# A change to a kernel

A Trainium2 kernel in raw Bass. Each change is traced through the code before it is run; then its result is given, and at the end why.

## The inputs

From the reference program:

~~~python
kernel_name = 'mk_metaformer_d1_conv_nchw256_r2_008c9d'
~~~

The reference program's inputs, by name, type and shape:

~~~text
x: float32 [4, 128, 32, 32]
L0_conv_qkv_cmp_w: float32 [128, 384]
L0_conv_qkv_cmp_b: float32 [384]
L0_conv_qkv_slc_w: float32 [128, 384]
L0_conv_qkv_slc_b: float32 [384]
L0_conv_cmpk_w1: float32 [2048, 256]
L0_conv_cmpk_b1: float32 [256]
L0_conv_cmpk_w2: float32 [256, 128]
L0_conv_cmpk_b2: float32 [128]
L0_conv_cmpv_w1: float32 [2048, 256]
L0_conv_cmpv_b1: float32 [256]
L0_conv_cmpv_w2: float32 [256, 128]
L0_conv_cmpv_b2: float32 [128]
L0_conv_pos_embed: float32 [1, 16, 128]
L0_conv_win_qkv_w: float32 [128, 384]
L0_conv_win_qkv_b: float32 [384]
L0_conv_win_proj_w: float32 [128, 128]
L0_conv_win_proj_b: float32 [128]
L0_conv_win_bias_table: float32 [169, 4]
L0_conv_proj_cmp_w: float32 [128, 128]
L0_conv_proj_cmp_b: float32 [128]
L0_conv_proj_slc_w: float32 [128, 128]
L0_conv_proj_slc_b: float32 [128]
L0_conv_gate_w1: float32 [128, 32]
L0_conv_gate_b1: float32 [32]
L0_conv_gate_w2: float32 [32, 3]
L0_conv_gate_b2: float32 [3]
L0_ffn_Wr: float32 [128, 8]
L0_ffn_br: float32 [8]
L0_ffn_ln_g: float32 [8, 128]
L0_ffn_ln_b: float32 [8, 128]
L0_ffn_W1: float32 [8, 128, 512]
L0_ffn_b1: float32 [8, 512]
L0_ffn_W2: float32 [8, 512, 128]
L0_ffn_b2: float32 [8, 128]
~~~

## The kernel

This version passes the check below. Parts that the changes do not touch are left out, as marked.

~~~python
import concourse.bass as bass
from concourse import mybir
import itertools
import math
from contextlib import ExitStack
F32 = mybir.dt.float32
U32 = mybir.dt.uint32
ALU = mybir.AluOpType
ACT = mybir.ActivationFunctionType
AX = mybir.AxisListType
B, C, H, W = 4, 128, 32, 32
N = H * W
NT = N // 128
HT = NT // 2
HEADS, HD = 4, 32
# ... lines 16 to 23 left out
WS = 7
GRID = 5
WTOK = WS * WS
# ... lines 27 to 31 left out
NWIN = GRID * GRID
NVW = (NWIN + 7) // 8
NPAIR = (NWIN + 1) // 2
NGRP = (NPAIR + 1) // 2
# ... lines 36 to 41 left out
NRING = 3
PSLOT = 6
O_LAG = 6
PW_LAG, OW_LAG = 2, 3
# ... lines 46 to 48 left out
WPARTS = [(0, 10), (10, 10), (20, 5)]
ROW = C + 2
SPLIT = 3
# ... lines 52 to 97 left out
def psum_plan():
# ... lines 99 to 119 left out
    for b in range(B):
# ... lines 121 to 134 left out
        for g in range(W_EARLY, NGRP + OW_LAG):
# ... lines 136 to 141 left out
            if 0 <= g - OW_LAG < NGRP:
                extra(f"OW{g - OW_LAG}@{b}")
            if g == SEL_STEP:
                put(2, f"sel@{b}")
        for t in range(NT + F_LAG):
# ... lines 147 to 171 left out
            if t == TAB_AT and b == SPLIT:
# ... lines 173 to 214 left out
def pair_rows(p):
    return 64 * (len(windows_of(p)) - 1) + WTOK
def group_shape(g):
    return HEADS * len(pairs_of(g)), pair_rows(2 * g)
def windows_of(p):
    return [w for w in (2 * p, 2 * p + 1) if w < NWIN]
def head_at(g, i, h):
    return ((h // 2 * len(pairs_of(g)) + i) * 2 + h % 2) * WTOK
def build(nc, x, wqkv_c, wqkv_s, wqkv_w, w1k, w1v, w2k, w2v, gate_w1, gate_w2, projs, wr, fw1, fw2, fb1,
          fgb, fb2, bias_tab, cols_d, rows_d, ident_d, bias_d, before_d, pad_d, xs_d, z_d, t_d, out):
    plan, fills = psum_plan()
    with ExitStack() as ctx:
        def sb(name, shape, dt=F32):
            return ctx.enter_context(nc.sbuf_tensor(name, shape, dt))
        def sem(name):
            return ctx.enter_context(nc.semaphore(name))
# ... lines 231 to 244 left out
        before = sb("before", [128, 128])
        ones = sb("ones", [128, 128])
        wbias = sb("wbias", [128, 2, 2, 2 * WTOK])
# ... lines 248 to 253 left out
        def col(name, p0=0, p1=128):
            return cols[p0:p1, COL[name]:COL[name] + 1]
# ... lines 256 to 260 left out
        xhatT = sb("xhatT", [128, H, W])
        xblk = sb("xblk", [128, NBLK, NPOS])
        xwin = sb("xwin", [128, NWIN, WPAD])
# ... lines 264 to 269 left out
        owT = sb("owT", [128, N])
# ... lines 271 to 277 left out
        r_vw = sb("r_vw", [128, NWIN * C])
        vw = r_vw[0:WTOK, :].rearrange("p (w c) -> p w c", w=NWIN)
        pos_rows = r_vw[:, 0:2 * C]
        b1k = sb("b1k", [128, 2])
        kbdw = sb("kbdw", [128, 2, NWIN * WTOK])
        kbd = sb("kbd", [128, 2, 256])
        qwT = sb("qwT", [128, NWIN * WTOK])
# ... lines 285 to 289 left out
        R = sb("R", [128, 6192])
        PT = R[:, 0:2 * HEADS * PSLOT * 128].rearrange("p (a h n) -> p a h n", a=2, h=HEADS)
# ... lines 292 to 296 left out
        WIN = 2 * HEADS * WTOK
# ... lines 298 to 305 left out
        wx_room = sb("wx_room", [128, WROOM * W1X])
        xrow_room = sb("xrow_room", [128, XROOM * ROW])
        g_cmp, g_win = wx_room[:, 0:N], wx_room[:, N:2 * N]
# ... lines 309 to 383 left out
        bank_full = [sem(f"bank_full{i}") for i in range(8)]
        bank_read = [sem(f"bank_read{i}") for i in range(8)]
        const_in, proj_in, wk_in, wv_in = sem("const_in"), sem("proj_in"), sem("wk_in"), sem("wv_in")
        w2_in, win_in, tail_in, ffn_in = sem("w2_in"), sem("win_in"), sem("tail_in"), sem("ffn_in")
        bias_in = sem("bias_in")
        x_in, out_done = sem("x_in"), [sem(f"out_done{i}") for i in range(2)]
        zeroed, bq_ready = sem("zeroed"), sem("bq_ready")
        var_ready, rstd_ready = sem("var_ready"), sem("rstd_ready")
        xhat_tok_ready, xblk_ready = sem("xhat_tok_ready"), sem("xblk_ready")
        xwin_ready = sem("xwin_ready")
        hk_ready = sem("hk_ready")
        gate_exp_ready, gates_ready, rzs_ready = sem("gate_exp_ready"), sem("gates_ready"), sem("rzs_ready")
        max_ready, prob_ready = sem("max_ready"), sem("prob_ready")
        wscore_half = sem("wscore_half")
        impcol_ready, sel_ready, xg_in = sem("impcol_ready"), sem("sel_ready"), sem("xg_in")
        xg_ready = sem("xg_ready")
# ... lines 400 to 405 stand in the diff
        t_ready, t_stored = sem("t_ready"), sem("t_stored")
        pay_ready, pay2_ready, scattered = sem("pay_ready"), sem("pay2_ready"), sem("scattered")
        dve_done = sem("dve_done")
        table_step, tail_ready, table_in = sem("table_step"), sem("tail_ready"), sem("table_in")
        tab_columns = sem("tab_columns")
        pad_in, t_in = sem("pad_in"), sem("t_in")
        xrow_in = [sem(f"xrow_in{i}") for i in range(XRING)]
        wx_ready = sem("wx_ready")
        y_out = [sem(f"y_out{i}") for i in range(XRING)]
        y_ready = sem("y_ready")
        zz_in = [[sem(f"zz_in{i}{j}") for j in range(2)] for i in range(2)]
        sum_half, sum_ready, dest_ready = sem("sum_half"), sem("sum_ready"), sem("dest_ready")
        def bank(name):
            k = plan[name][0]
            return ps[:, 512 * k:512 * k + 512]
        def filled(name):
            k, n = plan[name]
            return bank_full[k], n + 1
        def copied(name):
            k, n = plan[name]
            return bank_read[k], n + 2
        def full_sem(name):
            return bank_full[plan[name][0]]
        def read_sem(name):
            return bank_read[plan[name][0]]
        def two_banks(name):
            k = plan[name][0]
            return ps[:, 512 * k:512 * k + 1024].rearrange("p (a n) -> p a n", a=2)
# ... lines 434 to 439 stand in the diff
            return y_out[n % XRING], 16 * (n // XRING + 1)
        def last_of_batch(b):
            return b in (SPLIT - 1, B - 1)
        def wparts(dst, i):
            w0, nw = WPARTS[i]
            return dst[..., w0 * WTOK:(w0 + nw) * WTOK], nw * WTOK
        block = ctx.enter_context(nc.Block())
        @block.sync
        def _(sp):
# ... lines 449 to 455 left out
            for j in range(2):
                for i in range(2):
                    sp.dma_start(wbias[64 * j:64 * j + WTOK, :, i, :], bias_tab.rearrange("r (a n) -> r a n", a=2))\
# ... lines 459 to 469 left out
            sp.wait_ge(*filled("xt1@0"))
            sp.dma_start(x_sb[:, :], x[1, :, :]).then_inc(x_in, 16)
            for b in range(B):
                if b + 2 < B:
                    sp.wait_ge(*filled(f"xt1@{b + 1}"))
# ... lines 475 to 477 left out
                sp.nop(nofuse=True)
# ... lines 479 to 481 left out
                if b + 2 == B:
# ... lines 483 to 490 left out
                    sp.wait_ge(*filled(f"xt1@{b + 1}"))
# ... lines 492 to 500 left out
            def rows_written(q):
                if q:
                    sp.wait_ge(pad_in, 16 * (1 + E))
                sp.wait_ge(scattered, 16 * 2 * NT * (B if q else SPLIT))
# ... lines 505 to 511 left out
            def load_sums(b):
                done = NDONE if b < SPLIT else NALL
                for n in range(done - XRING, done):
                    sp.wait_ge(*row_stored(n))
                if b >= 2:
                    sp.wait_ge(*filled(f"out1@{b - 2}"))
# ... lines 518 to 524 left out
            sp.wait_ge(*filled(f"SW{NGRP - 1}@{B - 1}"))
            for n in range(NALL):
# ... lines 527 to 531 left out
                if n == STEP_OS + XRING:
                    sp.wait_ge(*filled(f"Os1@{B - 1}"))
# ... lines 534 to 541 left out
        def _(pool):
            gp = nc.gpsimd
            gp.memset(minus_half[:, :], -0.5)
            gp.memset(euler[:, :], math.e)
            gp.memset(ones[:, :], 1.0).then_inc(zeroed, 1)
            gp.memset(xwin[:, :, :], 0.0).then_inc(zeroed, 1)
            gp.memset(gw2_sb[:, :], 0.0).then_inc(zeroed, 1)
            gp.memset(wbias[:, :, :, :], 0.0).then_inc(zeroed, 1)
# ... lines 550 to 553 left out
            gp.memset(kbd[:, :, :], 0.0).then_inc(zeroed, 1)
            def inverse_root(k):
                pool.wait_ge(var_ready, k + 1)
                gp.tensor_tensor(rstd[:, :], vpe[:, :], minus_half[:, :], ALU.pow).then_inc(rstd_ready, 1)
            def second_inverse_root(k, b):
                inverse_root(k)
                pool.wait_ge(rstd_ready, k + 1)
                gp.tensor_tensor(var2[:, 0, :], rstd[:, :], mv[:, :, 1], ALU.mult).then_inc(rstd2_step, 1)
                pool.wait_ge(rstd2_step, 5 * b + 1)
                gp.tensor_tensor(var2[:, 1, :], var2[:, 0, :], rstd[:, :], ALU.mult).then_inc(rstd2_step, 1)
                pool.wait_ge(rstd2_step, 5 * b + 2)
                gp.tensor_scalar(var2[:, 0, :], var2[:, 1, :], EPS_T, None, ALU.add).then_inc(rstd2_step, 1)
                pool.wait_ge(rstd2_step, 5 * b + 3)
                gp.tensor_tensor(rstd2[:, :], var2[:, 0, :], minus_half[:, :], ALU.pow).then_inc(rstd2_step, 1)
                pool.wait_ge(rstd2_step, 5 * b + 4)
                gp.tensor_tensor(var2[:, 1, :], rstd2[:, :], rstd[:, :], ALU.mult).then_inc(rstd2_step, 1)
            def windows_of_image(h):
                pool.wait_ge(*copied(f"xh0@{h}"))
                pool.wait_ge(*copied(f"xh1@{h}"))
                if h > 0:
                    pool.wait_ge(*filled(f"vw{NVW - 1}@{h - 1}"))
                    pool.wait_ge(*filled(f"qw{len(WPARTS) - 1}@{h - 1}"))
                pool.nop(nofuse=True)
                for wr in range(GRID):
                    nr = min(WS, H - WS * wr)
                    for wc, nw in ((0, GRID - 1), (GRID - 1, 1)):
                        ncol = WS if wc == 0 else W - WS * wc
                        last = gp.tensor_copy(
                            xwin[:, GRID * wr + wc:GRID * wr + wc + nw, 0:WTOK].rearrange("p w (r c) -> p w r c", r=WS)[:, :, 0:nr, 0:ncol],
                            xhatT[:, WS * wr:WS * wr + nr, WS * wc:WS * wc + nw * ncol].rearrange("p r (w c) -> p w r c", w=nw))
                last.then_inc(xwin_ready, 1)
            def blocks_of_image(h):
# ... lines 586 to 588 left out
                for br in range(H // KS):
                    last = gp.tensor_copy(
# ... lines 591 to 593 left out
            def windows(b):
                for g in range(NGRP + 1):
                    if g < NGRP:
                        n, np_ = group_shape(g)
                        pool.wait_ge(wmax_ready, b * NGRP + g + 1)
                        v = tw[g % 3][0:np_, 0:n * WTOK].rearrange("p (a m) -> p a m", m=WTOK)
                        gp.tensor_tensor(v, v, nmw[0:np_, g % 3, 0:n].unsqueeze(2).to_broadcast([np_, n, WTOK]),
                                         ALU.add).then_inc(wsub_ready, 1)
                    if g >= 1:
                        n, np_ = group_shape(g - 1)
                        k = (g - 1) % 3
                        pool.wait_ge(wrz_ready, b * NGRP + g)
                        v = ew[k][0:np_, 0:n * WTOK].rearrange("p (a m) -> p a m", m=WTOK)
                        gp.tensor_tensor(v, v, rZw[0:np_, k, 0:n].unsqueeze(2).to_broadcast([np_, n, WTOK]),
                                         ALU.mult).then_inc(wprob_ready, 1)
                    if g in (3, 4):
                        pool.wait_ge(sel_ready, b + 1)
                        pool.nop(nofuse=True)
                        n = (NSEL - SEL_SP) // 2
                        for i in range(SEL_SP + n * (g - 3), SEL_SP + n * (g - 2)):
# ... lines 614 to 619 stand in the diff
                    if k:
                        pool.wait_ge(pay_ready, b + 1)
                    pool.nop(nofuse=True)
                gp.indirect_dma_start(xs_d, bass.IndirectOffsetOnAxis(pos[:, NT * k + t:NT * k + t + 1], 0),
                                      pay[:, k, t, :], None).then_inc(scattered, 16)
            def scatter_rows(b):
                sent = rows_ahead(b)
                for i in range((2 * NT - sent) // 2):
                    if b + 1 < SPLIT:
# ... lines 629 to 634 stand in the diff
                n = k - Y_LAG
                if not 0 <= n < NALL:
                    return
                pool.wait_ge(y_ready, n + 1)
                pool.nop(nofuse=True)
                gp.indirect_dma_start(z_d, bass.IndirectOffsetOnAxis(xrow(n)[:, C + 1:C + 2].bitcast(U32), 0),
                                      yrow(n), None).then_inc(y_out[n % XRING], 16)
            def second_pay(b):
                pool.wait_ge(xn_ready, 2 * b + 2)
                gp.tensor_copy(pay[:, 1, :, 0:C], pay[:, 0, :, 0:C]).then_inc(pay2_ready, 1)
            def second_weight(b):
                pool.wait_ge(ldif_ready, b + 1)
                gp.tensor_tensor(ldif[:, 1, :], euler[:, :], ldif[:, 0, :], ALU.pow).then_inc(lexp_ready, 1)
# ... lines 648 to 650 left out
            for b in range(B):
                h, prev = b + 1, b - 1
                if h < B:
                    inverse_root(2 * b + 1)
                if prev >= 0:
                    for j in range(rows_ahead(prev)):
                        scatter_row(prev, j // NT, j % NT)
                windows(b)
                if h < B:
                    windows_of_image(h)
                    blocks_of_image(h)
                if prev >= 0:
                    scatter_rows(prev)
                if h < B:
                    second_inverse_root(2 * b + 2, b)
            for k in range(STEP_OS + 1):
                expert_step(k)
            second_inverse_root(2 * B - 1, B - 1)
            for k in range(STEP_OS + 1, STEP_RK + 1):
                expert_step(k)
                if k == STEP_TT - 1:
                    second_pay(B - 1)
                if k == STEP_RT:
# ... lines 674 to 681 left out
        def _(act):
            sc = nc.scalar
            def copy_out(name, dst, src=None, bias=None, scale=1.0):
                act.wait_ge(*filled(name))
                src = bank(name) if src is None else src
                if bias is None:
                    ins = sc.activation(dst, src, ACT.Copy)
                else:
                    ins = sc.activation(dst, src, ACT.Identity, bias=bias, scale=scale)
                ins.then_inc(read_sem(name), 1)
# ... lines 692 to 695 left out
            def block_keys(h, i):
                copy_out(f"kc{i}@{h}", kcT[:, 16 * i:16 * i + 16, :].rearrange("p r c -> p (r c)"), bias=col("bk_c"))
            def block_values(h, i):
                copy_out(f"vc{i}@{h}", vcT[:, 16 * i:16 * i + 16, :].rearrange("p r c -> p (r c)"), bias=col("bv_c"))
            def queries(name, dst, i, which):
                copy_out(name, dst[:, 512 * i:512 * i + 512], bias=bq_scaled[:, which:which + 1], scale=SCALE)
            def router_input(b, i):
                copy_out(f"tt{i}@{b}", xtT[:, 512 * i:512 * i + 512])
            def window_queries(b, i):
                dst, n = wparts(qwT, i)
                copy_out(f"qw{i}@{b}", dst, bank(f"qw{i}@{b}")[:, 0:n], bias=col("bq_w"))
            def window_values(b, g):
                name = f"vw{g}@{b}"
                act.wait_ge(*filled(name))
                for j in range(2):
                    n = len(range(8 * g + j, min(8 * g + 8, NWIN), 2))
                    if n:
                        last = sc.activation(vw[:, 8 * g + j:min(8 * g + 8, NWIN):2, :],
                                             bank(name)[WPAD * j:WPAD * j + WTOK, 0:n * C].rearrange("p (w c) -> p w c", c=C), ACT.Copy)
                last.then_inc(read_sem(name), 1)
            def window_keys(h, i):
                name = f"kw{i}@{h}"
                act.wait_ge(*filled(name))
                for k, (mask, bias) in enumerate((("even", "bk_we"), ("odd", "bk_wo"))):
                    dst, n = wparts(kbdw[:, k, :], i)
                    last = sc.activation(dst, bank(name)[:, 0:n], ACT.Identity, bias=col(bias), scale=col(mask))
                last.then_inc(read_sem(name), 1)
            def key_blocks(h):
                name = f"k2@{h}"
                act.wait_ge(*filled(name))
                act.wait_ge(zeroed, 5)
                for k, (mask, bias) in enumerate((("even", "b2ke"), ("odd", "b2ko"))):
                    last = sc.activation(kbd[:, k, 0:NB], bank(name)[:, 0:NB], ACT.Identity, bias=col(bias), scale=col(mask))
                last.then_inc(read_sem(name), 1)
            def hidden_from_bank(name, dst, biases):
                act.wait_ge(*filled(name))
                for a in range(2):
                    last = sc.activation(dst[:, a, :], bank(name)[:, NB * a:NB * a + NB], ACT.Gelu, bias=biases[a])
                last.then_inc(read_sem(name), 1)
            def hidden_keys_in_place(h):
                act.wait_ge(*copied(f"mk@{h}"))
                for a in range(2):
                    last = sc.activation(hk[:, a, :], hk[:, a, :], ACT.Gelu, bias=b1k[:, a:a + 1])
                last.then_inc(hk_ready, 1)
            def gate_hidden(h):
                name = f"gh@{h}"
                act.wait_ge(*filled(name))
                sc.activation(gh[:, 0:QTOK], bank(name)[:, 0:QTOK], ACT.Gelu, bias=col("gate_b1")).then_inc(read_sem(name), 1)
            def gate_exp(h):
                act.wait_ge(*copied(f"gv@{h}"))
                sc.activation(ge[:, :, :], ge[:, :, :], ACT.Exp, scale=-1.0).then_inc(gate_exp_ready, 1)
            def exps(b, s, t, m):
                act.wait_ge(max_ready, b * 2 * NT + (NT if s == "s" else 0) + t + 1)
                for h in range(HEADS):
                    name = f"S{s}{t}{'ab'[h // 2]}@{b}"
                    total = Z[:, t % NRING, h:h + 1] if s == "c" else Zs[:, t, h:h + 1]
                    last = sc.activation(Pb[t % NRING][:, h, 0:m], bank(name)[:, (h % 2) * m:(h % 2) * m + m], ACT.Exp,
                                         bias=nmx[:, t % NRING, h:h + 1], accum_out=total)
                    if h % 2:
                        last.then_inc(read_sem(name), 1)
            def second_chunk(b, s, t, m1):
                name = f"T{s}{t}b@{b}"
                act.wait_ge(*filled(name))
                dst = PT[0:m1, 1, :, 128 * (t % PSLOT):128 * (t % PSLOT) + 128]
                src = bank(name)[0:m1, :].rearrange("p (h n) -> p h n", h=HEADS)
                if s == "c":
                    sc.activation(dst, src, ACT.Copy, accum_out=impacc[0:m1, 1, t:t + 1]).then_inc(read_sem(name), 1)
                else:
                    sc.activation(dst, src, ACT.Copy).then_inc(read_sem(name), 1)
            def second_pay(b):
                act.wait_ge(xn_ready, 2 * b + 2)
                sc.activation(pay[:, 1, :, 0:C], pay[:, 0, :, 0:C], ACT.Copy).then_inc(pay2_ready, 1)
            def second_weight(b):
                act.wait_ge(ldif_ready, b + 1)
                sc.activation(ldif[:, 1, :], ldif[:, 0, :], ACT.Exp).then_inc(lexp_ready, 1)
            def opening():
# ... lines 772 to 784 left out
                hidden_from_bank("mv@0", hv, [col(f"b1v{a}") for a in range(2)])
                key_blocks(0)
                gate_exp(0)
            def gates_by_channels(b, which, dst):
                for i in range(2):
                    copy_out(f"{which}{i}@{b}", dst[:, 512 * i:512 * i + 512])
# ... lines 791 to 795 left out
            def compressed_tiles(b):
                h, prev = b + 1, b - 1
                for t in range(NT + F_LAG):
# ... lines 799 to 837 left out
                            for i in range(2):
                                block_keys(h, i)
                        gates_by_rows(b)
                    if t == 9 and h < B:
                        for i in range(2):
                            block_values(h, i)
                    if t == 10:
# ... lines 845 to 850 stand in the diff
                    if g < NGRP:
                        n, np_ = group_shape(g)
                        act.wait_ge(wsub_ready, b * NGRP + g + 1)
                        sc.activation(ew[g % 3][0:np_, 0:n * WTOK], tw[g % 3][0:np_, 0:n * WTOK], ACT.Exp)\
                          .then_inc(wexp_ready, 1)
                    if 0 <= g - PW_LAG < NGRP:
                        for p in pairs_of(g - PW_LAG):
                            np_ = pair_rows(p)
                            name = f"PW{p}@{b}"
                            act.wait_ge(*filled(name))
# ... lines 861 to 866 stand in the diff
                h = b + 1
                for t in range(NT + F_LAG):
                    if t < NT:
                        exps(b, "s", t, 256)
                    if 0 <= t - C_LAG < NT:
                        second_chunk(b, "s", t - C_LAG, 128)
                    if t == T_LAG - 1:
# ... lines 874 to 876 left out
                    if t == NT and h < B:
                        hidden_keys_in_place(h)
                        hidden_from_bank(f"mv@{h}", hv, [col(f"b1v{a}") for a in range(2)])
                        gate_hidden(h)
                    if t == NT + 1:
                        selected_scales(b, 1)
                    if t == NT + 1 and h < B:
                        key_blocks(h)
                    if t == NT + 2 and h < B:
                        for i in range(2):
                            queries(f"qc{i}@{h}", qT, i, 0)
# ... lines 888 to 893 stand in the diff
                        expert_step(t - STEP_AT)
            def expert_weights(n):
                if n == NTILE[0]:
                    act.wait_ge(*copied("tb1"))
                e = act.value_load(tab_i[0:1, 0, n:n + 1], min_val=0, max_val=E - 1)
                if n >= WRING:
                    act.wait_ge(*copied(f"fh{n - WRING + H_LAG}"))
                sc.activation(wx(n), fw_sb[:, bass.ds(e, 1), 0:W1X].rearrange("p a n -> p (a n)"), ACT.Copy)\
                  .then_inc(wx_ready, 1)
            def expert_step(k):
# ... lines 904 to 908 left out
                act.wait_ge(*filled(f"fh{k}"))
                if n >= 4:
                    act.wait_ge(*filled(f"fx{n - 4 + Y_LAG}"))
                for c in range(HC):
                    last = sc.activation(hT(n)[:, 128 * c:128 * c + 128], bank(f"fh{k}")[:, C * c:C * c + C], ACT.Gelu,
                                         bias=wx(n)[:, O_B1 + c:O_B1 + c + 1])
                last.then_inc(read_sem(f"fh{k}"), 1)
# ... lines 916 to 947 left out
        def _(dve):
# ... lines 949 to 957 left out
            ve.tensor_scalar(bq_scaled[:, :], cols[:, COL["bq_c"]:COL["bq_c"] + 2], SCALE, None, ALU.mult).then_inc(bq_ready, 1)
# ... lines 959 to 964 left out
            def row_sums(src, tiles=range(NT), started=None):
                for t in tiles:
                    last = ve.bn_stats(stats[:, t, :], src[:, t, :])
# ... lines 968 to 970 left out
            def row_variances(eps):
                dve.nop(nofuse=True)
# ... lines 973 to 976 left out
            def normalised(k, src, dst, ready):
                dve.wait_ge(rstd_ready, k + 1)
                for t in range(NT):
                    last = ve.tensor_scalar(dst[:, t, :], src[:, t, :], mv[:, t, 0:1], rstd[:, t:t + 1],
                                            ALU.subtract, ALU.mult)
                    if t % 4 == 3:
                        last.then_inc(ready, 1)
            def window_keys(h, i):
                name = f"kw{i}@{h}"
                dve.wait_ge(*filled(name))
                for k, mask in enumerate(("even", "odd")):
                    dst, n = wparts(kbdw[:, k, :], i)
                    last = ve.tensor_scalar(dst, bank(name)[:, 0:n], col("bk_w"), col(mask), ALU.add, ALU.mult)
                last.then_inc(read_sem(name), 1)
            def compressed_values_and_gates(h):
                name = f"gv@{h}"
                dve.wait_ge(*filled(name))
# ... lines 994 to 998 left out
                ve.tensor_tensor(v_sb[0:M1, 1, :], bank(name)[0:M1, C:2 * C], rows[0:M1, ROW_B2V:ROW_B2V + C],
                                 ALU.add).then_inc(read_sem(name), 1)
# ... lines 1001 to 1005 left out
            def selected_scales(b, i):
# ... lines 1007 to 1009 left out
                ve.tensor_tensor(z_by_token(i).rearrange("p (t h d) -> p t h d", t=HT, h=HEADS),
                                 rZs[:, q, :].unsqueeze(3).to_broadcast([128, HT, HEADS, HD]),
                                 gtok[:, q, 1:2].unsqueeze(3).to_broadcast([128, HT, HEADS, HD]), ALU.mult)\
                  .then_inc(rzs_ready, 1)
            def branch_output(b, s, i):
                name, scale = f"O{s}{i}@{b}", f"{'gc' if s == 'c' else 'zs'}{i}@{b}"
                dst, by = (ocT, g_cmp) if s == "c" else (osT, z_slc)
                dve.wait_ge(*copied(scale))
                dve.wait_ge(*filled(name))
                ve.tensor_tensor(dst[:, 512 * i:512 * i + 512], bank(name), by[:, 512 * i:512 * i + 512], ALU.mult)\
                  .then_inc(read_sem(name), 1)
            def maxima(b, s, t, m):
                dve.wait_ge(*filled(f"S{s}{t}a@{b}"))
                dve.wait_ge(*filled(f"S{s}{t}b@{b}"))
# ... lines 1024 to 1027 left out
            def divide(b, t):
                dve.wait_ge(*copied(f"Sc{t}b@{b}"))
                link(ve.reciprocal(rZ[:, t % NRING, :], Z[:, t % NRING, :]))
                for h in range(HEADS):
                    v = Pb[t % NRING][:, h, 0:NB]
                    last = ve.tensor_scalar(v, v, rZ[:, t % NRING, h:h + 1],
                                            None, ALU.mult)
                last.then_inc(prob_ready, 1)
            def first_chunk(b, s, t):
                name = f"T{s}{t}a@{b}"
                dve.wait_ge(*filled(name))
                dst = PT[:, 0, :, 128 * (t % PSLOT):128 * (t % PSLOT) + 128]
                src = bank(name).rearrange("p (h n) -> p h n", h=HEADS)
                if s == "c":
                    ve.tensor_scalar(dst, src, 1.0, None, ALU.mult, ALU.add,
                                     accum_out=impacc[:, 0, t:t + 1]).then_inc(read_sem(name), 1)
                else:
                    ve.tensor_copy(dst, src).then_inc(read_sem(name), 1)
            def window_scores(b, g):
                n, np_ = group_shape(g)
                k, m, half = g % 3, n * WTOK, n * WTOK // 2
                dve.wait_ge(*filled(f"SW{g}@{b}"))
                dve.wait_ge(wscore_half, b * NGRP + g + 1)
                ve.scalar_tensor_tensor(
# ... lines 1052 to 1054 left out
                    op0=ALU.mult, op1=ALU.add).then_inc(read_sem(f"SW{g}@{b}"), 1)
                dve.wait_ge(*copied(f"SW{g}@{b}"))
                ve.tensor_reduce(nmw[0:np_, k, 0:n], tw[k][0:np_, 0:m].rearrange("p (a m) -> p a m", m=WTOK),
                                 AX.X, ALU.max, negate=True).then_inc(wmax_ready, 1)
            def window_sums(b, g):
                n, np_ = group_shape(g)
                k = g % 3
                dve.wait_ge(wexp_ready, b * NGRP + g + 1)
                link(ve.tensor_reduce(Zw[0:np_, k, 0:n],
                                      ew[k][0:np_, 0:n * WTOK].rearrange("p (a m) -> p a m", m=WTOK),
                                      AX.X, ALU.add))
                ve.reciprocal(rZw[0:np_, k, 0:n], Zw[0:np_, k, 0:n]).then_inc(wrz_ready, 1)
            def window_outputs(b, q):
                name = f"OW{q}@{b}"
                dve.wait_ge(*filled(name))
                for w in range(4 * q, min(4 * q + 4, NWIN)):
                    r0, nr, c0, ncol = window(w)
                    last = ve.scalar_tensor_tensor(
                        out=owT[:, :].rearrange("p (r c) -> p r c", c=W)[:, r0:r0 + nr, c0:c0 + ncol],
                        in0=bank(name)[:, WTOK * (w % 4):WTOK * (w % 4) + WTOK]
                        .rearrange("p (r c) -> p r c", r=WS)[:, 0:nr, 0:ncol], scalar=col("bv_w"),
                        in1=g_win.rearrange("p (r c) -> p r c", c=W)[:, r0:r0 + nr, c0:c0 + ncol],
                        op0=ALU.add, op1=ALU.mult)
                last.then_inc(read_sem(name), 1)
            def top_blocks(b):
                name = f"imp@{b}"
                dve.wait_ge(*filled(name))
                ve.tensor_copy(imprun[0:1, 0, :], bank(name)[0:1, 0:NB]).then_inc(read_sem(name), 1)
                dve.wait_ge(*copied(name))
                dve.nop(nofuse=True)
                link(ve.max(top[0:1, 0:8], imprun[0:1, 0, :]))
                dve.nop(nofuse=True)
                ve.max_index(topi[0:1, 0:8], top[0:1, 0:8], imprun[0:1, 0, :])
                link(ve.match_replace(imprun[0:1, 1, :], top[0:1, 0:8], imprun[0:1, 0, :], -1.0))
                dve.nop(nofuse=True)
                link(ve.max(top[0:1, 8:16], imprun[0:1, 1, :]))
                dve.nop(nofuse=True)
                link(ve.max_index(topi[0:1, 8:16], top[0:1, 8:16], imprun[0:1, 1, :]))
                ve.tensor_scalar(topc[0:1, :], topi[0:1, :], float(NBLK - 1), None, ALU.min).then_inc(sel_ready, 1)
            def flip(b, half, bias):
                name = f"sel@{b}"
                dve.wait_ge(*filled(name))
                last = ve.tensor_scalar(kdup[:, :, :, :],
                                        bank(name)[:, NSEL * NPOS * half:NSEL * NPOS * (half + 1)]
                                        .rearrange("p (k s) -> p k s", s=NPOS)
                                        .unsqueeze(2).to_broadcast([128, NSEL, 2, NPOS]), col(bias), None, ALU.add)
                if half:
                    last.then_inc(read_sem(name), 1)
# ... lines 1103 to 1107 left out
                link(ve.tensor_scalar(khalf[:, :, :], kflip[:, :, 0, :], col("m0"), None, ALU.mult))
            def selected_keys(b):
                flip(b, 0, "bk_s")
                for h in range(HEADS):
                    p0, p1 = HD * h, HD * h + HD
                    last = ve.scalar_tensor_tensor(
                        out=kbd[p0:p1, h % 2, :].rearrange("p (k i) -> p k i", i=NPOS), in0=kflip[p0:p1, :, 1, :],
                        scalar=col("m1", p0, p1), in1=khalf[p0:p1, :, :], op0=ALU.mult, op1=ALU.add)
                last.then_inc(kbd_sel_ready, 1)
                dve.wait_ge(kbd_sel_ready, b + 1)
            def selected_values(b):
                flip(b, 1, "bv_s")
                ve.scalar_tensor_tensor(
                    out=vselT[:, :].rearrange("p (k i) -> p k i", i=NPOS), in0=kflip[:, :, 1, :],
                    scalar=col("m1"), in1=khalf[:, :, :], op0=ALU.mult, op1=ALU.add).then_inc(vselT_ready, 1)
            def image_half(b, j):
# ... lines 1124 to 1126 left out
                dve.wait_ge(*filled(name))
                ve.tensor_tensor(t_tok[:, q, :].rearrange("p t c -> p (t c)"), bank(name),
                                 x_tok[b % 2][:, q, :].rearrange("p t c -> p (t c)"), ALU.add)\
                  .then_inc(read_sem(name), 1)
                dve.wait_ge(*copied(name))
                row_sums(t_tok, range(HT * j, HT * j + HT), t_ready if j and b + 1 < B else None)
            def router_logits(b):
                name = f"rt@{b}"
                dve.wait_ge(*filled(name))
                ve.tensor_tensor(lg[:, :, :], bank(name)[:, 0:NT * E].rearrange("p (t e) -> p t e", e=E),
                                 std2[:, :].unsqueeze(2).to_broadcast([128, NT, E]), ALU.mult)\
                  .then_inc(read_sem(name), 1)
# ... lines 1139 to 1141 left out
            def router_maxima(b):
                dve.wait_ge(*copied(f"rt@{b}"))
                dve.nop(nofuse=True)
# ... lines 1145 to 1148 left out
            def router_choices(b):
                dve.nop(nofuse=True)
# ... lines 1151 to 1160 left out
            def router_weights(b):
# ... lines 1162 to 1164 left out
                link(ve.tensor_tensor(wtop[:, 1, :], wtop[:, 0, :], ldif[:, 1, :], ALU.mult))
# ... lines 1166 to 1169 left out
            def ranks(b):
                name = f"rk@{b}"
                dve.wait_ge(*filled(name))
                last = ve.tensor_tensor(rkb[:, :, :], bank(name)[:, 0:NT * E].rearrange("p (t e) -> p t e", e=E),
                                        rows[:, ROW_BASE:ROW_BASE + E].unsqueeze(1).to_broadcast([128, NT, E]), ALU.add)
                if last_of_batch(b):
                    last = ve.tensor_copy(cnt[:, int(b >= SPLIT), :], bank(name)[:, NT * E:NT * E + E])
                last.then_inc(read_sem(name), 1)
# ... lines 1178 to 1182 left out
            def rows_of_picks(b):
                dve.wait_ge(*copied(f"rk@{b}"))
                for i in range(2):
                    last = ve.tensor_tensor(oneh[:, i, :, :], oneh[:, i, :, :], rkb[:, :, :], ALU.mult)
# ... lines 1187 to 1189 left out
            def payload(b):
# ... lines 1191 to 1193 left out
                for t in range(NT):
                    last = ve.tensor_scalar(pay[:, 0, t, 0:C], t_tok[:, t, :], mv[:, t, 0:1], var2[:, 1, t:t + 1],
                                            ALU.subtract, ALU.mult)
# ... lines 1197 to 1199 left out
            def opening():
# ... lines 1201 to 1205 left out
                for i in range(2):
                    name = f"vc{i}@0"
                    dve.wait_ge(*filled(name))
                    ve.tensor_scalar(vcT[:, 16 * i:16 * i + 16, :].rearrange("p r c -> p (r c)"), bank(name),
                                     col("bv_c"), None, ALU.add).then_inc(read_sem(name), 1)
                window_keys(0, 0)
                window_keys(0, 2)
                dve.wait_ge(*filled("pb"))
                ve.tensor_copy(pos_rows, bank("pb")[:, 0:2 * C]).then_inc(read_sem("pb"), 1)
                dve.wait_ge(*filled("pc"))
                ve.tensor_tensor(b1k[:, :], bank("pc")[:, 0:2], cols[:, COL["b1k0"]:COL["b1k0"] + 2], ALU.add)\
                  .then_inc(read_sem("pc"), 1)
                compressed_values_and_gates(0)
                gates(0)
            def compressed_tiles(b):
                h, prev = b + 1, b - 1
                for t in range(NT + F_LAG):
# ... lines 1223 to 1243 left out
                    if t == 5 and h < B:
                        if prev >= 0:
                            dve.wait_ge(*filled(f"xh1@{b}"))
# ... lines 1247 to 1262 left out
            def window_stage(b):
# ... lines 1264 to 1270 left out
                for g in range(W_EARLY, NGRP + OW_LAG):
                    if g == SEL_STEP + 1:
                        selected_keys(b)
                    if g == SEL_STEP + 2:
                        selected_values(b)
                    if g < NGRP:
                        window_scores(b, g)
                    if g <= NGRP:
                        window_sums(b, g - 1)
                    if 0 <= g - OW_LAG < NGRP:
# ... lines 1281 to 1287 stand in the diff
                        maxima(b, "s", t, 256)
                    if 0 <= t - C_LAG < NT:
                        first_chunk(b, "s", t - C_LAG)
                    if t == HT + 1:
                        selected_scales(b, 0)
                    if t == O_LAG + 1:
                        branch_output(b, "s", 0)
# ... lines 1295 to 1298 left out
                    if b == SPLIT:
# ... lines 1300 to 1332 left out
            def running_sums(stages):
                n = 2 ** stages
                for i, (k0, k1) in enumerate(((0, 1), (1, 2), (2, 1), (1, 2))[0:stages]):
                    src, dst = run[k0], run[k1]
                    step(ve.tensor_tensor(dst[:, E:E + n], src[:, E:E + n], src[:, E - 2 ** i:E - 2 ** i + n], ALU.add))
            def list_columns(q, first_row):
                m = NTILE[q]
                if q:
                    dve.wait_ge(*filled("tb0"))
                ve.tensor_scalar(tab[0:m, 0:1], tabf[0:m, 0:1], float(E - 1), None, ALU.min)
                ve.tensor_tensor(tab[0:m, 1:2], first_row, col("j128", 0, m), ALU.add).then_inc(tab_columns, 1)
            def first_list():
                m = NTILE[0]
                step(ve.tensor_scalar(past[0:m, 0, 0:E], run[1][0:m, E:2 * E], col("j", 0, m), None, ALU.is_le))
                step(ve.tensor_scalar(past[0:m, 1, 0:E], run[0][0:m, E:2 * E], -128.0, float(CAP), ALU.mult, ALU.add))
                step(ve.tensor_tensor(past[0:m, 1, 0:E], past[0:m, 1, 0:E], past[0:m, 0, 0:E], ALU.mult))
# ... lines 1349 to 1353 left out
            def second_list_parts():
# ... lines 1355 to 1358 left out
                step(ve.scalar_tensor_tensor(out=jump[:, :], in0=jump[:, :], scalar=128.0,
                                             in1=rows[:, ROW_JUMP:ROW_JUMP + 2 * E], op0=ALU.mult, op1=ALU.add))
            def second_list():
                m = NTILE[1]
                step(ve.tensor_scalar(past[0:m, 0, :], run[2][0:m, E:3 * E], col("j", 0, m), None, ALU.is_le))
                ve.tensor_tensor(past[0:m, 1, :], past[0:m, 0, :], rows[0:m, ROW_NEXT:ROW_NEXT + 2 * E], ALU.mult)
                step(ve.tensor_tensor(past[0:m, 2, :], past[0:m, 0, :], jump[0:m, :], ALU.mult))
                step(ve.tensor_reduce(tabf[0:m, :], past[0:m, 1:3, :], AX.X, ALU.add))
                step(ve.scalar_tensor_tensor(out=tabf[0:m, 1:2], in0=marks[0:m, 0:1], scalar=128.0,
                                             in1=tabf[0:m, 1:2], op0=ALU.mult, op1=ALU.add))
                list_columns(1, tabf[0:m, 1:2])
            def table_rows(q):
                m, at_ = NTILE[q], NTILE[0] * q
                dve.wait_ge(*filled(f"tb{q}"))
                ve.tensor_copy(tab_i[:, :, at_:at_ + m],
                               bank(f"tb{q}")[0:1, 0:256].rearrange("p (k j) -> p k j", k=2)[:, :, 0:m])\
                  .then_inc(read_sem(f"tb{q}"), 1)
                dve.wait_ge(*copied(f"tb{q}"))
            def expert_step(k):
                name, n = f"fx{k}", k - Y_LAG
                dve.wait_ge(*filled(name))
# ... lines 1380 to 1383 left out
                if k < NALL:
                    dve.wait_ge(wx_ready, k + 1)
                    if k >= 4:
                        dve.wait_ge(*filled(f"fh{k - 4 + H_LAG}"))
                    last = ve.tensor_scalar(xe[:, k % 4, :], bank(name)[:, C:2 * C], wx(k)[:, O_G:O_G + 1],
                                            wx(k)[:, O_LB:O_LB + 1], ALU.mult, ALU.add)
                last.then_inc(read_sem(name), 1)
                if 0 <= n + 1 < NALL:
                    expert_of[n + 1] = dve.value_load(tab_i[0:1, 0, n + 1:n + 2], min_val=0, max_val=E - 1)
                if 0 <= n < NALL:
# ... lines 1394 to 1396 left out
                    ve.tensor_scalar(yrow(n), yb[:, n % 2, :], xrow(n)[:, C:C + 1], None, ALU.mult)\
# ... lines 1398 to 1460 left out
        def _(pe):
# ... lines 1462 to 1468 left out
            def transposes(name, srcs, k, m):
                claim(name)
                for j, src in enumerate(srcs):
                    last = tr(bank(name)[0:m, k * j:k * j + k], src, ident[0:k, 0:k])
# ... lines 1473 to 1493 left out
            def gate_hidden(h):
                name = f"gh@{h}"
                claim(name)
                for q in range(NQ):
                    last = mm(bank(name)[GH * q:GH * q + GH, 0:QTOK], gw1_sb[:, :], xhatT[:, QTOK // W * q:QTOK // W * (q + 1), :],
                              start=True, stop=True)
                last.then_inc(full_sem(name), 1)
            def window_projection(b, name, k, i):
                w0, nw = WPARTS[i]
                project(f"{name}{i}@{b}", qkvw_sb[:, C * k:C * k + C], xwin[:, w0:w0 + nw, 0:WTOK], nw * WTOK)
            def window_values(b, g):
                name = f"vw{g}@{b}"
                claim(name)
                for i, w in enumerate(range(8 * g, min(8 * g + 8, NWIN), 2)):
                    nw = min(2, NWIN - w)
                    last = mm(bank(name)[0:WPAD * nw, C * i:C * i + C], xwin[:, w:w + nw, :].rearrange("p w m -> p (w m)"),
                              qkvw_sb[:, 2 * C:3 * C], start=True, stop=True)
                last.then_inc(full_sem(name), 1)
            def key_layer(h, steps_):
                for step in steps_:
                    a, s = divmod(step, NPOS)
# ... lines 1515 to 1518 left out
                    r, c = divmod(s, KS)
# ... lines 1520 to 1524 left out
            def value_layer(h, steps_):
                for step in steps_:
                    a, s = divmod(step, NPOS)
# ... lines 1528 to 1531 left out
                    r, c = divmod(s, KS)
# ... lines 1533 to 1547 left out
            def compressed_values_and_gates(h):
# ... lines 1549 to 1551 left out
                pe.nop(nofuse=True)
# ... lines 1553 to 1557 left out
                pe.nop(nofuse=True)
# ... lines 1559 to 1571 left out
            def first_scores(h):
                pe.wait_ge(*copied(f"qc1@{h}"))
                pe.wait_ge(*copied(f"k2@{h}"))
                pe.nop(nofuse=True)
# ... lines 1576 to 1597 left out
            def window_scores(b, g):
# ... lines 1599 to 1602 left out
                for i, p in enumerate(pairs_of(g)):
                    for j, w in enumerate(windows_of(p)):
                        for k in range(2):
                            p0 = 64 * k
                            last = mm(scores_of[64 * j:64 * j + WTOK, k, 2 * WTOK * i:2 * WTOK * (i + 1)],
                                      qwT[p0:p0 + 64, WTOK * w:WTOK * w + WTOK],
                                      kbdw[p0:p0 + 64, :, WTOK * w:WTOK * w + WTOK], start=True, stop=True)
                            if i == len(pairs_of(g)) - 1 and j == len(windows_of(p)) - 1:
                                last.then_inc(wscore_half if k else full_sem(f"SW{g}@{b}"), 1)
            def window_turns(b, q):
                pe.wait_ge(wprob_ready, b * NGRP + q + 1)
                for i, p in enumerate(pairs_of(q)):
# ... lines 1615 to 1617 left out
                    pe.nop(nofuse=True)
                    for h in range(HEADS):
                        o = head_at(q, i, h)
                        last = tr(bank(name)[0:WTOK, 128 * h:128 * h + np_],
                                  ew[q % 3][0:np_, o:o + WTOK], ident[0:np_, 0:np_])
                    last.then_inc(full_sem(name), 1)
            def window_outputs(b, q):
                name = f"OW{q}@{b}"
                claim(name)
                for i, p in enumerate(pairs_of(q)):
                    pe.wait_ge(*copied(f"PW{p}@{b}"))
                    pe.nop(nofuse=True)
                    for j, w in enumerate(windows_of(p)):
                        for h in range(HEADS):
                            last = mm(bank(name)[HD * h:HD * h + HD, WTOK * (w % 4):WTOK * (w % 4) + WTOK],
                                      vw[:, w, HD * h:HD * h + HD], ptw[0:WTOK, p % 4, h, 64 * j:64 * j + WTOK],
                                      start=True, stop=True)
                last.then_inc(full_sem(name), 1)
# ... lines 1636 to 1639 left out
            def gates_by_rows(b):
                transposes(f"gb@{b}", [gtok[:, HT * j:HT * j + HT, :].rearrange("p t g -> p (t g)") for j in range(2)], 128, 3 * HT)
            def selected_scales(b, i):
                pe.wait_ge(rzs_ready, 2 * b + i + 1)
                transposes(f"zs{i}@{b}", [z_by_token(i)[:, C * t:C * t + C] for t in range(HT)], 128, 128)
            def two_branches_by_tokens(b, j):
                if j == 0:
# ... lines 1647 to 1652 stand in the diff
                for t in range(HT):
                    for i, src in ((0, ocT), (2, owT)):
                        mm(bank(f"pj{j}@{b}")[:, C * t:C * t + C], src[:, 128 * (HT * j + t):128 * (HT * j + t) + 128],
                           proj_sb[:, i, :], start=False, stop=False)
            def third_branch_by_tokens(b, j):
                pe.wait_ge(*copied(f"Os{j}@{b}"))
                for t in range(HT):
# ... lines 1660 to 1666 left out
            def router_logits(b):
# ... lines 1668 to 1671 left out
                pe.nop(nofuse=True)
# ... lines 1673 to 1686 left out
            def opening():
# ... lines 1688 to 1709 left out
                for a in range(2):
                    last = mm(bank("pc")[:, a:a + 1], pos_rows[:, C * a:C * a + C], col("quads"),
# ... lines 1712 to 1720 left out
            def compressed_tiles(b):
                h, prev = b + 1, b - 1
                for t in range(NT + F_LAG):
# ... lines 1724 to 1770 left out
                    if t == 10:
                        window_values(b, 2)
                        window_values(b, 3)
                        gates_by_channels(b, "gw", 2)
                    if t >= NT + 1:
                        if t == NT + 1:
# ... lines 1777 to 1779 left out
                            pe.nop(nofuse=True)
                        window_scores(b, t - NT - 1)
            def window_stage(b):
# ... lines 1783 to 1792 left out
                for g in range(W_EARLY, NGRP + OW_LAG):
                    if g < NGRP:
                        window_scores(b, g)
                    if g == NGRP + 1:
                        for i in range(2):
                            pe.wait_ge(*copied(f"qs{i}@{b}"))
                        pe.nop(nofuse=True)
# ... lines 1800 to 1803 left out
                    if 0 <= g - PW_LAG < NGRP:
                        window_turns(b, g - PW_LAG)
                    if 0 <= g - OW_LAG < NGRP:
                        if g == OW_LAG:
                            pe.wait_ge(*copied(f"vw{NVW - 1}@{b}"))
                        window_outputs(b, g - OW_LAG)
# ... lines 1810 to 1819 left out
            def selected_tiles(b):
                h = b + 1
                for t in range(NT + F_LAG):
# ... lines 1823 to 1831 left out
                    if t == O_LAG + 1:
                        pe.wait_ge(*copied(f"vt@{b}"))
                        pe.nop(nofuse=True)
# ... lines 1835 to 1848 left out
                    if t == TAB_AT and b == SPLIT:
# ... lines 1850 to 1928 left out
def kernel(**inputs):
# ... lines 1930 to 1941 left out
    for s, k in (("c", "cmp"), ("s", "slc"), ("w", "win")):
        bias = p[f"qkv_{k}_b" if s != "w" else "win_qkv_b"]
# ... lines 1944 to 2010 left out
~~~

## The check

Each version is built for the chip and then run in the instruction-level simulator with its race detector on. The run must end, and the outputs must be finite and agree with the reference within bounds. A version can fail by a data race, a semaphore race, a deadlock, NaN or inf, wrong values, a read of memory that it has not written, or a refusal by the build. The simulator fills memory that was never written with NaN and refuses most reads of bytes that still belong to an earlier tile.

## Change 1, to the kernel above

~~~diff
--- before.py
+++ after.py
@@ -400,6 +400,7 @@
         kbd_sel_ready, vselT_ready = sem("kbd_sel_ready"), sem("vselT_ready")
         wmax_ready, wsub_ready, wexp_ready = sem("wmax_ready"), sem("wsub_ready"), sem("wexp_ready")
         wrz_ready, wprob_ready = sem("wrz_ready"), sem("wprob_ready")
+        last_windows = sem("last_windows")
         xn_ready = sem("xn_ready")
         rstd2_step = sem("rstd2_step")
         ldif_ready, lexp_ready, picks_ready = sem("ldif_ready"), sem("lexp_ready"), sem("picks_ready")
@@ -434,6 +435,20 @@
         def window(w):
             r, c = divmod(w, GRID)
             return WS * r, min(WS, H - WS * r), WS * c, min(WS, W - WS * c)
+        def window_pieces(q):
+            pieces = []
+            for w in range(4 * q, min(4 * q + 4, NWIN)):
+                r, c = divmod(w, GRID)
+                if pieces and c and c < GRID - 1 and pieces[-1][0] + pieces[-1][1] == w:
+                    pieces[-1][1] += 1
+                else:
+                    pieces.append([w, 1])
+            return pieces
+        def window_piece(name, w, nw):
+            r0, nr, c0, ncol = window(w)
+            src = bank(name)[:, WTOK * (w % 4):WTOK * (w % 4 + nw)].rearrange("p (w r c) -> p w r c", w=nw, r=WS)[:, :, 0:nr, 0:ncol]
+            dst = owT[:, :].rearrange("p (r c) -> p r c", c=W)[:, r0:r0 + nr, c0:c0 + nw * ncol].rearrange("p r (w c) -> p w r c", w=nw)
+            return src, dst
         def row_loaded(n):
             return xrow_in[n % XRING], 16 * (n // XRING + 1)
         def row_stored(n):
@@ -614,6 +629,12 @@
                             idx = pool.value_load(topc[0:1, i:i + 1], min_val=0, max_val=NBLK - 1)
                             last = gp.tensor_copy(xg[:, i, :], xblk[:, bass.ds(idx, 1), :].rearrange("p a s -> p (a s)"))
                         last.then_inc(xg_ready, 1)
+            def last_window_gates(b):
+                pool.wait_ge(*copied(f"OW{NGRP - 1}@{b}"))
+                for i in range(2):
+                    pool.wait_ge(*copied(f"gw{i}@{b}"))
+                pool.nop(nofuse=True)
+                gp.tensor_tensor(owT[:, :], owT[:, :], g_win, ALU.mult).then_inc(last_windows, 1)
             def scatter_row(b, k, t):
                 if t == 0:
                     pool.wait_ge(pay2_ready if k else pay_ready, b + 1)
@@ -629,6 +650,8 @@
                         pool.wait_ge(max_ready, (b + 1) * 2 * NT + NT + i + 1)
                     for j in (sent + 2 * i, sent + 2 * i + 1):
                         scatter_row(b, j // NT, j % NT)
+                    if b + 1 == SPLIT and i == 1:
+                        last_window_gates(b + 1)
             def rows_ahead(b):
                 return ROWS_EARLY if b == B - 2 else 0
             def expert_step(k):
@@ -845,6 +868,13 @@
                         window_values(b, 2)
                         window_values(b, 3)
                         gates_by_channels(b, "gw", g_win)
+            def last_window_outputs(b, q):
+                name = f"OW{q}@{b}"
+                act.wait_ge(*filled(name))
+                for w, nw in window_pieces(q):
+                    src, dst = window_piece(name, w, nw)
+                    last = sc.activation(dst, src, ACT.Identity, bias=col("bv_w"))
+                last.then_inc(read_sem(name), 1)
             def window_stage(b):
                 h = b + 1
                 for g in range(NGRP + OW_LAG):
@@ -861,6 +891,8 @@
                             sc.activation(ptw[0:WTOK, p % 4, :, 0:np_],
                                           bank(name)[0:WTOK, :].rearrange("p (h n) -> p h n", h=HEADS)[:, :, 0:np_],
                                           ACT.Copy).then_inc(read_sem(name), 1)
+                    if h == B and 0 <= g - OW_LAG < NGRP:
+                        last_window_outputs(b, g - OW_LAG)
                 if h < B:
                     copy_out(f"mk@{h}", hk[:, :, :].rearrange("p a m -> p (a m)"), bank(f"mk@{h}")[:, 0:2 * NB])
             def selected_tiles(b):
@@ -888,6 +920,7 @@
                     if t == STEP_AT - 1 and h == B:
                         act.wait_ge(ffn_in, 16 * (HC + 3))
                         act.wait_ge(*copied("tb0"))
+                        act.wait_ge(last_windows, 1)
                         for n in range(W_AHEAD):
                             expert_weights(n)
                     if t >= STEP_AT and h == B:
@@ -1281,7 +1314,8 @@
                         if g == OW_LAG:
                             for i in range(2):
                                 dve.wait_ge(*copied(f"gw{i}@{b}"))
-                        window_outputs(b, g - OW_LAG)
+                        if b < B - 1:
+                            window_outputs(b, g - OW_LAG)
             def selected_tiles(b):
                 for t in range(NT + F_LAG):
                     if t < NT:
@@ -1647,6 +1681,8 @@
                     pe.wait_ge(*copied(f"gb@{b}"))
                 pe.wait_ge(*copied(f"Oc{j}@{b}"))
                 pe.wait_ge(*copied(f"OW{NGRP - 1}@{b}"))
+                if b == B - 1:
+                    pe.wait_ge(last_windows, 1)
                 claim(f"pj{j}@{b}")
                 pe.nop(nofuse=True)
                 mm(bank(f"pj{j}@{b}"), gT[:, j, :], bias_sb[:, :], start=True, stop=False)
~~~

### Trace

1. Hunks in diff order.
 - New semaphore `last_windows`.
 - `window_pieces(q)` and `window_piece(name, w, nw)`: source and destination views over an OW bank and `owT`.
 - Pool: `last_window_gates(b)` multiplies `owT` by `g_win` in place and increments `last_windows`. It is called in `scatter_rows` when `b + 1 == SPLIT and i == 1`.
 - ACT: `last_window_outputs` moves OW banks to `owT` with bias `bv_w` and increments `read_sem`. It is called for `h == B` in `window_stage`.
 - ACT: a wait on `last_windows` before the first `expert_weights`.
 - DVE: `window_outputs` is skipped for b = 3.
 - PE: a wait on `last_windows` in `two_branches_by_tokens` for b = 3.

2. Pieces. N = 1024, GRID = 5, WS = 7, NWIN = 25, NPAIR = 13, NGRP = 7.
 - q=0: [0,4]. q=1: w4 has c=4 and stands alone; w5 has c=0 and starts anew; 6 and 7 join it: [4,1],[5,3].
 - q=2: w8 (c=3) is first: [8,1],[9,1],[10,2]. q=3: [12,2],[14,1],[15,1].
 - q=4: [16,3],[19,1]. q=5: [20,4]. q=6: [24,1].
 Does a merged piece mix widths? Column 4 (width 4) never joins, since `c < GRID - 1`, and nothing joins it, since the next window has c=0. All 25 windows appear once.

3. Shapes for [5,3]: r0=7, nr=7, c0=0, ncol=7. The source is bank columns 49*1 to 49*4, viewed as (3,7,7). The destination is rows 7:14, columns 0:21, viewed as p w r c = (128,3,7,7). For [20,4]: nr=4, source (4,4,7), destination rows 28:32, columns 0:28. For [24,1]: 4 by 4, source columns 0:49, destination rows and columns 28:32. Source and destination agree. The largest source end is 196, inside 512. Three free dims and a partition dim fit the four-dimensional operand form. The ACT output is fp32 in SBUF and its input is PSUM, which ScalarE may read.

4. Values. The old result was (bank + bv_w) * g_win. The new one is Identity(bank + bv_w), then `ALU.mult` by `g_win` over all 1024 columns. The windows tile the 32 by 32 grid exactly, so every column is written once before the multiply and multiplied once. The results match.

5. Is `last_window_gates` called exactly once? Pool at b=3 has prev=2 and runs `scatter_rows(2)`. There `b + 1 == SPLIT` holds (3 == 3), and the argument is 3 = B-1. For b=0 and 1 it is false, and for the last batch `scatter_rows` is not printed with b+1 == 3. The trip i=1 exists if (16 - ROWS_EARLY)//2 is at least 2; ROWS_EARLY's value is left out. Nothing printed contradicts it.

6. Deadlock around Pool. Pool first runs `windows(3)`, whose last action is `wprob_ready` for group 6, then four scatter rows of batch 2, then waits for OW6@3. Early rows of batch 2, if there are any, would already gate `windows(3)` on `pay_ready`. The k=1 rows wait for `pay2_ready`, which comes from a `second_pay` call at a left-out place; this chain does not include anything ACT does after `last_windows`, unless that call stands unusually late. OW6@3 needs PE turns (wprob 6) and ACT copies of PW, none of which wait for `last_windows`. PE's new wait comes after its wait for `copied(OW6@3)`, so all OW matmuls are issued already. No cycle shows.

7. ACT against PE order. ACT at step g does exp(g), PW copies of group g-2, then OW(g-3). PE at step g does scores(g), turns(g-2), outputs(g-3). At g=3: ACT empties PW4 and PW5, then waits for OW0. PE posts PW4 and PW5 before claiming OW0. At g=6: PW8 and PW9, then OW3. At g=9: exp and PW are past, OW6 alone. The orders agree, and ACT's loop starts at g=0, so OW0 to OW6 are all emptied. DVE no longer waits for OW directly.

8. Bank semaphores. `last.then_inc(read_sem(name), 1)` gives one increment for each OW tile, as the DVE version did, so `copied` counts n+2 still hold. Can DVE and ACT both increment for the same tile? For b=3 `if b < B - 1` shuts the DVE call; for b<3 `h == B` shuts ACT's. Each bank's next fill claims after the read, which orders increments by different engines. A bank has one reader at a time, so no collision arises from the move.

9. `owT` old readers. ACT's first write for b=3 follows `filled("OW0@3")`. The PE matmuls for pj1@2 read `owT`. By the Trainium skill's TensorE page MATMULs start and complete in program order, so they are finished if issued before OW0@3. Their call place is left out, but the earlier DVE writer of `owT` had the same need; its own path could also have been through the pj bank. PE's batch order makes them earlier than window outputs of batch 3. DVE's batch 2 writes were awaited by PE through `copied(OW6@2)`.

10. Pool's inputs. `copied(OW6@3)` is the increment on ACT's last piece; ScalarE's queue is strict FIFO, and each prior tile had its own increment. `copied(gw0@3)` and `copied(gw1@3)` cover ACT's writes of `g_win`. In-place elementwise work has equal addresses and stays within each core's 16 partitions. GpSimd touches only SBUF here. PE and ACT both wait for the multiply's own increment, which fires when writes have landed.

11. `g_win` reuse. It is `wx_room[:, N:2*N]`. The expert weights overwrite `wx_room` from ACT; `act.wait_ge(last_windows, 1)` stands before `for n in range(W_AHEAD)`, and later `expert_weights` follow on the same queue. Other views into that room, such as where `z_slc` lies, are left out, so an ACT write through `z_slc` cannot be judged.

12. Waits lost with the DVE block. DVE used to wait for OW(g-3), which implied wprob(g-3). Is `rZw[k]` now overwritten while Pool still multiplies by it? `window_sums(g)` writes slot g%3, last read by Pool's product of group g-3. DVE waits for `wexp_ready` of g; ACT's exp waits for `wsub_ready` of g; Pool issues sub(g) after product(g-2), hence after product(g-3), on the same partitions. Example g=5: sub(5) follows product(3), product(2) before it. `nmw` and `tw` slots are covered by the same exp wait. Closed.

13. Other DVE writes after window stage: `first_chunk("s", 0)` writes PT in R, where window buffers may lie. It waits for a T bank filled by PE after the turns and OW matmuls of the window stage, so these reads are finished. `maxima` may now run while OW5 or OW6 matmuls proceed; its output lines are left out, and `nmx` is a separately ringed statistic. `kbd` is written at SEL_STEP+1 behind `filled("sel@3")`.

14. Weighing. Shapes, values, counts and the visible orders close. The riskiest access is Pool's in-place product over `owT` and `g_win`, closed toward its consumers by `pe.wait_ge(last_windows, 1)` and `act.wait_ge(last_windows, 1)`. Remaining doubt lies in hidden aliases of `wx_room` and in ROWS_EARLY. The forecast is a pass.

Verdict before the run: it passes the check (chance of passing: 80 in 100).

### Result

The version passed the check. It also gave the right result on a Trainium2 chip.

## Why change 1 passed

A near version failed with a data race:

~~~text
RaceCondition: Single-core race (core 0)
WRITE(wx_room) without proper synchronization with prior op READ(wx_room) which is Pool instruction #248, but this WRITE is only synchronized with Pool instructions through #231.
Prior Instruction I-2851 :  PL TensorTensor out=[dt.float32@owT_set:[[1024, 128], [1, 1024]]] in=[dt.float32@owT_set:[[1024, 128], [1, 1024]], dt.float32@wx_room_set+1024:[[2072, 128], [1, 1024]]] op=AluOpType.mult  update:S[last_windows]++1
Current Instruction I-4269 : ACT Activation out=[dt.float32@wx_room_set+518:[[2072, 128], [1, 518]]] in=[dt.float32@w1_sb_set:R[Activation_tmp_4267][[8240, 128], [1, 518]], 0, 1, 0] func=ActivationFunctionType.Copy  update:S[wx_ready]++1
~~~

From that version to this one:

~~~diff
--- before.py
+++ after.py
@@ -651,4 +651,6 @@
                     for j in (sent + 2 * i, sent + 2 * i + 1):
                         scatter_row(b, j // NT, j % NT)
+                    if b + 1 == SPLIT and i == 1:
+                        last_window_gates(b + 1)
             def rows_ahead(b):
                 return ROWS_EARLY if b == B - 2 else 0
@@ -683,6 +685,4 @@
                 if prev >= 0:
                     scatter_rows(prev)
-                if h == B:
-                    last_window_gates(b)
                 if h < B:
                     second_inverse_root(2 * b + 2, b)
@@ -921,4 +921,5 @@
                         act.wait_ge(ffn_in, 16 * (HC + 3))
                         act.wait_ge(*copied("tb0"))
+                        act.wait_ge(last_windows, 1)
                         for n in range(W_AHEAD):
                             expert_weights(n)
~~~

The most exposed access is Pool's `gp.tensor_tensor(owT[:, :], owT[:, :], g_win, ALU.mult)`. `g_win` is `wx_room[:, N:2 * N]`, columns 1024 to 2047, and `expert_weights` copies into that same room. In the near version's message, the read is Pool TensorTensor I-2851 at `wx_room_set+1024`. The write is ACT I-4269, 518 columns from offset 518, so it covers 518 to 1035 and hits columns 1024 to 1035. A copy at offset 0 would stop at 517 and miss `g_win`.

ACT was ordered only behind Pool instruction #231, and the multiply is #248. The rule, from the message, is that a write must be ordered behind the earlier read on another engine. `act.wait_ge(*copied("tb0"))` and `act.wait_ge(ffn_in, 16 * (HC + 3))` did not supply that order.

This version adds `act.wait_ge(last_windows, 1)` before `for n in range(W_AHEAD)`. The multiply's own `then_inc(last_windows, 1)` meets it, and later `expert_weights` follow on the same ACT stream. The call also moves up to `i == 1` in `scatter_rows(2)`. That likely shortens ACT's wait; the new wait with the old call place is not run.

The other consumer, PE, has `pe.wait_ge(last_windows, 1)`. The multiply's inputs are covered by the waits on `copied` of OW6@3 and of both gw tiles.

The trace in hindsight. The forecast was right. Steps 10 and 11 decided it: the producer waits, and the `last_windows` wait ahead of the overwrite of `wx_room`. Step 11 did not compute which slot overlaps; the message shows the copy at offset 518.

Step 7 is false in "At g=3: ACT empties PW4 and PW5" and in the same pairs for PE. Group g - 2 = 1 holds pairs 2 and 3, as `pair_rows(2 * g)` indicates, so they are PW2 and PW3. The order argument stands.

Step 12 is loose in "covered by the same exp wait". `window_scores(g)` writes `tw` and `nmw` before `window_sums(g)` waits for `wexp_ready` of g. The order comes from the earlier wait in `window_sums(g - 2)`, which puts the exp and the subtraction of group g - 3 behind it. The conclusion holds.

Steps 5 (ROWS_EARLY), 6 (place of `second_pay`), 8 (`claim`), 9 (place of the pj matmuls) and 13 (`maxima`, buffers in R) rested on left-out lines or a guess. The pass settles them for the simulator: the call occurs, there is no deadlock, and no hidden view of `wx_room` or `owT` races.

To carry over. When a read of a buffer moves to another engine, find every later writer of the bytes it shares with other views, here `g_win` and `wx(n)` in `wx_room`, and check that each is ordered behind the moved read.
